# A change to a kernel

A Trainium2 kernel in raw Bass. Each change is traced through the code before it is run; then its result is given, and at the end why.

## The inputs

The reference program's inputs, by name, type and shape:

~~~text
L0_attn_x: float32 [2, 1024, 512]
L0_attn_Wq: float32 [512, 512]
L0_attn_bq: float32 [512]
L0_attn_Wk: float32 [512, 512]
L0_attn_bk: float32 [512]
L0_attn_Wv: float32 [512, 512]
L0_attn_bv: float32 [512]
L0_attn_Wg: float32 [512, 512]
L0_attn_bg: float32 [512]
L0_attn_Wo: float32 [512, 512]
L0_attn_bo: float32 [512]
L0_ffn_Wr: float32 [512, 32]
L0_ffn_Wg: float32 [32, 512, 352]
L0_ffn_Wu: float32 [32, 512, 352]
L0_ffn_Wd: float32 [32, 352, 512]
L0_ffn_Wsg: float32 [512, 1408]
L0_ffn_Wsu: float32 [512, 1408]
L0_ffn_Wsd: float32 [1408, 512]
L0_ffn_Wse: float32 [512, 1]
L0_c: float32 [2, 512]
L0_wmod: float32 [512, 3072]
~~~

## The kernel

This version passes the check below. Parts that the changes do not touch are left out, as marked.

~~~python
import concourse.bass as bass
from concourse import mybir
from contextlib import ExitStack
F32 = mybir.dt.float32
F32R = mybir.dt.float32r
BF16 = mybir.dt.bfloat16
F16 = mybir.dt.float16
I32 = mybir.dt.int32
U32 = mybir.dt.uint32
ALU = mybir.AluOpType
ACT = mybir.ActivationFunctionType
P = 128
B, T, D = 2, 1024, 512
H, DK = 16, 32
CS = 64
KC = D // P
TPB = T // P
NT = B * TPB
HG = P // DK
NG = H // HG
SW = P + HG
LN_EPS = 1e-5
DEN_EPS = 1e-6
E, TOPK, CAP = 32, 4, 64
RW = E + 2
F, FS = 352, 1408
def raw(ap):
    return ap.bitcast(F32)
# ... lines 29 to 34 left out
def wait_tile(eng, sem, j, b, d=0, per=1, k=None):
# ... lines 36 to 50 left out
def attention(nc, io, scr):
    with ExitStack() as ctx:
        def sb(name, shape, dt=F32):
            return ctx.enter_context(nc.sbuf_tensor(name, shape, dt))
# ... lines 55 to 68 left out
        NSTAGE = 3
# ... lines 70 to 81 left out
        hT = [sb(f"hT{i}", [P, 2, KC, P], F32R) for i in range(2)]
# ... lines 83 to 102 left out
        bank = [ctx.enter_context(nc.psum_tensor(f"bank{i}", [P, D], F32)) for i in range(4)]
        psS = ctx.enter_context(nc.psum_tensor("psS", [P, 2, 512], F32))
        psN = ctx.enter_context(nc.psum_tensor("psN", [P, 2, 512], F32))
        waited_pool, waited_dve, waited_sp = (io[f"waited_{e}"] for e in ("pool", "dve", "sp"))
# ... lines 107 to 153 left out
        with nc.Block() as block:
# ... lines 155 to 270 left out
                        pool.tensor_tensor(h2[bl], h2[bl], mod["sb"][:, bl, :], ALU.add).then_inc(h2_done, 1)
# ... lines 272 to 500 left out
            def _(pe):
# ... lines 502 to 529 left out
                def step(j, b):
# ... lines 531 to 538 left out
                    if real(j, b, 1):
# ... lines 540 to 542 left out
                        for c in range(2):
                            wait_tile(pe, state_done, j, b, 1, 2, c)
                            rows = slice(c * CS, (c + 1) * CS)
                            for g in range(NG):
                                last = nc.tensor.matmul(psS[:, g // 2, (g % 2) * SW:(g % 2 + 1) * SW],
# ... lines 548 to 567 left out
                    if real(j, b, 1):
# ... lines 569 to 571 left out
                        for g in range(NG):
                            last = nc.tensor.transpose(bank[3][:, g * P:(g + 1) * P], feat[bl][:, g * P:(g + 1) * P],
# ... lines 574 to 587 left out
                    if real(j, b, 1):
# ... lines 589 to 592 left out
                        for c in range(2):
                            wait_tile(pe, blocks_done, j, b, 1, 2, c + 1)
                            for g in range(NG):
                                last = nc.tensor.matmul(psN[c * CS:(c + 1) * CS, g // 2, (g % 2) * SW:(g % 2 + 1) * SW],
                                                        qT[:, g, c * CS:(c + 1) * CS], blocks[c][:, g, :],
                                                        start=True, stop=True)
                        last.then_inc(n_mm, 1)
                run_steps(pe, step)
FCH = FS // P
GROUP = 3
NGROUPS = -(-FCH // GROUP)
SUB = 4
UNITS = NT // SUB
XPU = 4
FIRST_X = 2
LAST_X = FIRST_X + E // XPU
TABLE_COLS = 8 + E + 2 * NT + P
FX = -(-F // P)
RAW_SLOTS = 4
S1 = CAP // 8
def chunks_of(g):
    return GROUP if g < NGROUPS - 1 else FCH - GROUP * (NGROUPS - 1)
def chunk_no(u, c, last):
# ... lines 616 to 666 stand in the diff
            return ctx.enter_context(nc.sbuf_tensor(name, shape, dt))
        def sem(name):
            return ctx.enter_context(nc.semaphore(name))
        logits, ident = io["logits"], io["ident"]
        FD = GROUP * D
        x2s = sb("x2s", [P, NT, D])
        gb = sb("gb", [P, B, D])
        ws = [sb(f"ws{c}", [P, 2, 3 * D], F32R) for c in range(GROUP)]
        ws_raw = sb("ws_raw", [P, 3 * D])
        hT = sb("h2T_unit", [P, SUB, 2, KC, P], F32R)
        guT = [sb(f"guT{c}", [P, 2, SUB * P], F32R) for c in range(GROUP)]
        sil = sb("sil", [P, SUB * P])
        gu = sb("gu", [P, SUB * P])
        dn_tmp = [sb(f"dn_tmp{i}", [P, D]) for i in range(2)]
        sig4 = sb("sig4", [P, SUB])
        wx_raw = sb("wx_raw", [P, RAW_SLOTS, FX * D])
        wx = [sb(f"wx_{n}", [P, 2, FX * D], F32R) for n in ("gate", "up", "down")]
        rows = [sb(f"rows{i}", [P, D]) for i in range(2)]
        xs = [sb(f"xs{i}", [P, 2, KC, P], F32R) for i in range(2)]
        low_g, low_u = sb("low_g", [CAP, F]), sb("low_u", [CAP, F])
        xg, xu = sb("xg", [CAP, F]), sb("xu", [CAP, F])
        xgu = sb("xgu", [CAP, FX * P])
        xguT = sb("xguT", [P, FX, P], F32R)
        low_y = sb("low_y", [CAP, D])
        ye = sb("ye", [CAP, D])
        sig = sb("sig", [P, NT])
        w_top = sb("w_top", [P, NT, TOPK])
        slot_top = sb("slot_top", [P, NT, TOPK], I32)
        w_now = sb("w_now", [P, TOPK])
        slot_now = sb("slot_now", [P, TOPK], I32)
        tok_of_slot = sb("tok_of_slot", [P, E // 2], I32)
        tok_now = sb("tok_now", [P, 2], I32)
        free = wx_raw[:].rearrange("p s n -> p (s n)")
        used = [0]
        def take(n):
            used[0] += n
            return free[:, used[0] - n:used[0]]
        def by_tile(ap, n=E):
            return ap.rearrange("p (t e) -> p t e", e=n)
        PE_ = NT * E
        prob = by_tile(take(PE_))
        one_hot_flat, picked_flat = take(TOPK * PE_), take(TOPK * PE_)
        one_hot = one_hot_flat.rearrange("p (t k e) -> p t k e", k=TOPK, e=E)
        picked = picked_flat.rearrange("p (t k e) -> p t k e", k=TOPK, e=E)
# ... lines 711 to 714 left out
        before = take(P // 2).bitcast(BF16)
# ... lines 716 to 730 left out
        inv_i = sb("inv_i", [P, 2, 8], I32)
        bankA = [ctx.enter_context(nc.psum_tensor(f"bankA{i}", [P, D], F32)) for i in range(2)]
        bankB = [ctx.enter_context(nc.psum_tensor(f"bankB{i}", [P, D], F32)) for i in range(2)]
        psXG = ctx.enter_context(nc.psum_tensor("psXG", [P, D], F32))
        psXU = ctx.enter_context(nc.psum_tensor("psXU", [P, D], F32))
        psT = ctx.enter_context(nc.psum_tensor("psT", [P, D], F32))
# ... lines 737 to 739 left out
        x2_in, gb_in, table_in, hT_in = sem("x2_in"), sem("gb_in"), sem("table_in"), sem("hT_in")
        wgu_in, wgu_hi, wgu_lo = sem("wgu_in"), sem("wgu_hi"), sem("wgu_lo")
        wdn_in, wdn_hi, wdn_lo = sem("wdn_in"), sem("wdn_hi"), sem("wdn_lo")
        gate_mm, up_mm, sil_done, gu_done = sem("gate_mm"), sem("up_mm"), sem("sil_done"), sem("gu_done")
        gu_hi, gu_lo = sem("gu_hi"), sem("gu_lo")
        dn_mm, dn_evac, dn_added, sig4_done = sem("dn_mm"), sem("dn_evac"), sem("dn_added"), sem("sig4_done")
        wx_in = [sem(f"wx_in{i}") for i in range(RAW_SLOTS)]
        wxg_hi, wxd_hi = sem("wxg_hi"), sem("wxd_hi")
        wxg_lo, wxd_lo = sem("wxg_lo"), sem("wxd_lo")
# ... lines 749 to 753 left out
        xd_mm, y_low, ye_add, ye_out = sem("xd_mm"), sem("y_low"), sem("ye_add"), sem("ye_out")
        slot_copied, w_copied = sem("slot_copied"), sem("w_copied")
        y_in = [[sem(f"y_in{i}{k}") for k in range(TOPK)] for i in range(2)]
        cm_step, cm_done, cb_added = sem("cm_step"), sem("cm_done"), sem("cb_added")
        r_chain, r_exp, r_pe, r_consts = sem("r_chain"), sem("r_exp"), sem("r_pe"), sem("r_consts")
        r_dve, tok_moved, out_done = sem("r_dve"), sem("tok_moved"), sem("out_done")
        waited_pool, waited_pe = io["waited_pool"], io["waited_pe"]
        ye_rows = scr["ye"].rearrange("e c d -> (e c) d")
        h2_rows = scr["h2"].rearrange("b j p d -> (b j p) d")
        h2T_tiles = scr["h2T"].rearrange("b j p n -> p (b j) n")
# ... lines 764 to 766 left out
        cm = [free[:, (8 + i) * D:(9 + i) * D] for i in range(2)]
        gu_w, down_w = slice(0, 2 * D), slice(2 * D, 3 * D)
        def raw_value(m, x):
            per_unit = 64
            return per_unit * x + sum(32 if k % 3 == 2 else 16 for k in range(m % RAW_SLOTS, m + 1, RAW_SLOTS))
        def tile_no(kind, s, r):
            return 4 * (s - 2) + r if kind == "combine4" else 2 * UNITS + 2 * s + r
        def tile_uses(kind, s, r):
            return 2 * (s - 2) + r // 2 + 1 if kind == "combine4" else UNITS + s + 1
        def tile_batch(kind, s, r):
            return 0 if kind == "combine4" else 1
        with nc.Block() as block:
            @block.sync
            def _(sp):
                sp.dma_start(tables[:], io["tables"]).then_inc(table_in, 16)
                def load_gu(n):
                    if n:
                        sp.wait_ge(wgu_lo, n)
                    sp.dma_start(ws_raw[:, gu_w], io["ws"][n][:, gu_w]).then_inc(wgu_in, 16)
                def load_down(n):
                    if n:
                        sp.wait_ge(wdn_lo, n)
                    sp.dma_start(ws_raw[:, down_w], io["ws"][n][:, down_w]).then_inc(wdn_in, 16)
                load_gu(0)
                sp.dma_start(raw(hT[:].rearrange("p i s c t -> p i (s c t)")), h2T_tiles[:, 0:SUB, :]).then_inc(hT_in, 16)
                load_down(0)
                for n in range(1, GROUP):
                    load_gu(n)
# ... lines 795 to 851 stand in the diff
                pool.memset(xgu[:, F:FX * P], 0.0).then_inc(r_consts, 1)
                pool.memset(ones, 1.0).then_inc(r_consts, 1)
                pool.wait_ge(x2_in, 16)
                def unit(g, s, kind, order):
# ... lines 856 to 862 stand in the diff
                                pool.tensor_copy(tok_now[:], tok_of_slot[:, bass.ds(x * 2, 2)]).then_inc(tok_copied, 1)
                                pool.wait_ge(tok_copied, x + 1)
                                pool.sem_inc(waited_pool, 1)
# ... lines 866 to 871 stand in the diff
                            if r == 0 and not (isinstance(u, int) and u == 0):
                                pool.wait_ge(dn_added, SUB * u)
                            if r == 0 and kind == "combine4":
                                pool.wait_ge(cb_added, tile_no(kind, s, 2) + 1)
                            if r == 0 and kind == "combine2":
                                pool.wait_ge(cb_added, tile_no(kind, s, 1) + 1)
                            pool.tensor_tensor(x2s[:, i], x2s[:, i], dn_tmp[r % 2][:], ALU.add).then_inc(dn_added, 1)
                        elif what == "fetch":
                            i = tile_no(kind, s, r)
                            if r == 0:
                                pool.wait_ge(wxg_lo, 2 + 2 * E)
                                pool.wait_ge(wxd_lo, 2 + E)
                            pool.wait_ge(cm_done, i + 1)
# ... lines 885 to 906 stand in the diff
                def split_down_w(n, c):
                    act.wait_ge(wdn_in, 16 * (n + 1))
                    nc.scalar.copy(ws[c][:, 0, down_w], ws_raw[:, down_w]).then_inc(wdn_hi, 1)
                for n in range(GROUP):
                    split_gu_w(n, n)
                    split_down_w(n, n)
                def unit(g, s, kind, order):
                    u, x = UNITS * g + s, UNITS * g + s - FIRST_X
                    e0 = x * XPU
                    for what, r in order:
                        q, e = chunk_no(u, r, g == NGROUPS - 1), e0 + r
                        if what == "gate":
                            act.wait_ge(gate_mm, q + 1)
                            if not (isinstance(q, int) and q == 0):
                                act.wait_ge(gu_done, q)
                            nc.scalar.activation(sil[:], pair[r][0][:], ACT.Silu).then_inc(sil_done, 1)
                        elif what == "up":
                            act.wait_ge(gu_done, q + 1)
                            if not (isinstance(u, int) and u == 0):
                                act.wait_ge(dn_mm, SUB * u)
                            nc.scalar.copy(guT[r][:, 0], gu[:]).then_inc(gu_hi, 1)
                        elif what == "new_gu":
                            act.wait_ge(up_mm, q + 1)
                            split_gu_w(GROUP * (g + 1) + r, r)
                        elif what == "new_down":
                            act.wait_ge(dn_mm, SUB * u)
                            split_down_w(GROUP * g + r, r)
                        elif what == "route" and r == 0:
# ... lines 935 to 946 stand in the diff
                            act.wait_ge(wx_in[slot], raw_value(3 * r + 2, x))
                            nc.scalar.copy(wx[2][:, 0], wx_raw[:, slot]).then_inc(wxd_hi, 1)
                        elif what == "rows":
                            act.wait_ge(rows_mm, 1 + 2 * x + r + 1)
# ... lines 951 to 961 stand in the diff
                            act.wait_ge(mid_mm, 1 + e + 1)
                            act.wait_ge(xd_mm, 1 + e)
                            nc.scalar.copy(xguT[:, :, 0:CAP], psT[:, 0:FX * CAP].rearrange("p (c m) -> p c m", c=FX))\
                                .then_inc(mid_hi, 1)
                        elif what == "exp_down":
# ... lines 967 to 975 stand in the diff
                               (ye_add, 1), (cm_done, 2)):
                    dve.sem_inc(s_, v_)
                links = [0]
                def link(ins):
                    links[0] += 1
                    ins.then_inc(r_chain, 1)
                    dve.wait_ge(r_chain, links[0])
                def split_gu_w(n, c):
                    dve.wait_ge(wgu_hi, n + 1)
                    nc.vector.tensor_tensor(ws[c][:, 1, gu_w], ws_raw[:, gu_w], raw(ws[c][:, 0, gu_w]), ALU.subtract)\
                        .then_inc(wgu_lo, 1)
                def split_down_w(n, c):
                    dve.wait_ge(wdn_hi, n + 1)
                    nc.vector.tensor_tensor(ws[c][:, 1, down_w], ws_raw[:, down_w], raw(ws[c][:, 0, down_w]), ALU.subtract)\
# ... lines 990 to 993 left out
                def route(r):
                    v = nc.vector
                    if r == 0:
# ... lines 997 to 999 left out
                        v.tensor_tensor(prob, logits[:, :, 0:E], small[:, 0].unsqueeze(2).broadcast_to((P, NT, E)),
                                        ALU.subtract).then_inc(r_dve, 1)
# ... lines 1002 to 1005 left out
                        for t in range(NT):
                            last = v.max(top[:, t], prob[:, t])
                        link(last)
                        for t in range(NT):
                            last = v.max_index(top_i[:, t], top[:, t], prob[:, t])
# ... lines 1011 to 1041 left out
                    elif r == 3:
# ... lines 1043 to 1047 left out
                        v.tensor_tensor(digit0, digit0, token_id.unsqueeze(2).broadcast_to((P, NT, E * S1)), ALU.mult)\
                            .then_inc(r_dve, 1)
                    else:
                        dve.wait_ge(r_pe, 2)
                        for h in range(2):
                            src = (psXG if h == 0 else psXU)[:, 0:P].rearrange("p (e c) -> p c e", c=S1)
                            link(v.tensor_tensor(inv[:, h], src, own_half.unsqueeze(1).broadcast_to((P, S1, NT)), ALU.mult))
                        link(v.tensor_reduce(inv_f[:], inv[:], axis=mybir.AxisListType.X, op=ALU.add))
                        v.tensor_copy(inv_i[:], inv_f[:]).then_inc(r_dve, 1)
                def unit(g, s, kind, order):
                    u, x = UNITS * g + s, UNITS * g + s - FIRST_X
# ... lines 1059 to 1071 stand in the diff
                            split_gu_w(GROUP * (g + 1) + r, r)
                        elif what == "new_down":
                            split_down_w(GROUP * g + r, r)
                        elif what == "down":
                            if r == 0:
                                dve.wait_ge(r_exp, 2)
                                if g == 0 and isinstance(s, int) and s == 0:
                                    dve.wait_ge(gb_in, 16)
                                else:
                                    dve.wait_ge(dn_evac, SUB * u)
                                nc.vector.tensor_copy(sig4[:], sig[:, bass.ds(s * SUB, SUB)]).then_inc(sig4_done, 1)
                                dve.wait_ge(sig4_done, u + 1)
                            dve.wait_ge(dn_mm, SUB * u + r + 1)
                            if not (isinstance(u, int) and u == 0 and r < 2):
                                dve.wait_ge(dn_added, SUB * u + r - 1)
                            nc.vector.scalar_tensor_tensor(dn_tmp[r % 2][:], down_bank[r][:], sig4[:, r:r + 1],
# ... lines 1088 to 1098 stand in the diff
                                                    ALU.subtract).then_inc(wxd_lo, 1)
                        elif what == "rows":
                            dve.wait_ge(rows_hi, 2 * x + r + 1)
# ... lines 1102 to 1112 stand in the diff
                            nc.vector.tensor_tensor(xgu[:, 0:F], xg[:], xu[:], ALU.mult).then_inc(xgu_done, 1)
                        elif what == "mid":
                            dve.wait_ge(mid_hi, e + 1)
                            nc.vector.tensor_tensor(xguT[:, :, CAP:P], psT[:, 0:FX * CAP].rearrange("p (c m) -> p c m", c=FX),
# ... lines 1117 to 1123 stand in the diff
                            nc.vector.tensor_copy(w_now[:], w_top[:, i, :]).then_inc(w_copied, 1)
                            dve.wait_ge(w_copied, i + 1)
                            dve.wait_ge(y_in[r % 2][0], 16 * tile_uses(kind, s, r))
                            if r >= 2:
                                dve.wait_ge(cb_added, i - 1)
                            nc.vector.tensor_scalar(cm[r % 2], y_buf[r % 2][0], w_now[:, 0:1], None, ALU.mult)\
                                .then_inc(cm_step, 1)
                            for k in range(1, TOPK):
                                dve.wait_ge(cm_step, TOPK * i + k)
                                dve.wait_ge(y_in[r % 2][k], 16 * tile_uses(kind, s, r))
                                nc.vector.scalar_tensor_tensor(cm[r % 2], y_buf[r % 2][k], w_now[:, k:k + 1], cm[r % 2],
                                                               ALU.mult, ALU.add).then_inc(cm_step, 1)
# ... lines 1136 to 1142 stand in the diff
                    pe.sem_inc(s_, 1)
                def product(out_, pairs):
                    passes = [(l[i], r[k]) for l, r in pairs for i, k in ((0, 0), (0, 1), (1, 0))]
                    for n, (l, r) in enumerate(passes):
                        last = nc.tensor.matmul(out_, l, r, start=n == 0, stop=n == len(passes) - 1)
                    return last
                def halves(ap, cols):
                    return ap[:, 0, cols], ap[:, 1, cols]
                def in_unit(part, c):
                    return hT[:, :, part, c, :]
                def unit(g, s, kind, order):
                    u, x = UNITS * g + s, UNITS * g + s - FIRST_X
                    e0, nch = x * XPU, chunks_of(g)
                    first = isinstance(u, int) and u == 0
                    for what, r in order:
                        q, e = chunk_no(u, r, g == NGROUPS - 1), e0 + r
                        if what in ("gate", "up"):
                            which = 0 if what == "gate" else 1
                            if what == "gate":
                                pe.wait_ge(wgu_lo, GROUP * g + r + 1)
                                if r == 0:
                                    pe.wait_ge(hT_in, 16 * (u + 1))
                            if r == 0 and not first:
                                pe.wait_ge(dn_evac, SUB * u - 1 + which)
# ... lines 1167 to 1178 left out
                        elif what == "route" and r == 1:
# ... lines 1180 to 1182 left out
                            for t in range(NT - 1):
                                left = NT - 1 - t
                                last = nc.tensor.matmul(psXG[:, (t + 1) * E:NT * E], ones,
# ... lines 1186 to 1188 left out
                        elif what == "route" and r == 3:
                            pe.wait_ge(r_dve, 3)
                            for h, ps in ((0, psXG), (1, psXU)):
                                for t in range(NT):
                                    last = nc.tensor.matmul(ps[:, 0:P], digit1[:, t, h * P:(h + 1) * P],
                                                            digit0[:, t, h * P:(h + 1) * P], start=t == 0, stop=t == NT - 1)
                            last.then_inc(r_pe, 1)
                        elif what == "rows":
# ... lines 1197 to 1199 left out
                            for c in range(KC):
                                last = nc.tensor.transpose(psT[:, c * P:(c + 1) * P], v[:, c, :], ident[:])
                            last.then_inc(rows_mm, 1)
                        elif what == "gu":
                            pe.wait_ge(rows_lo, 1 + 2 * x + r // 2 + 1)
                            pe.wait_ge(wxg_lo, 2 + 2 * (e + 1))
                            pe.wait_ge(xadd, 1 + e)
                            for c in range(KC):
                                for ps, w in ((psXG, wx[0]), (psXU, wx[1])):
                                    for part in range(2):
                                        last = nc.tensor.matmul(ps[:, 0:F], xs[r // 2][:, r % 2, c, :],
                                                                w[:, part, c * F:(c + 1) * F],
                                                                start=c == 0 and part == 0, stop=c == KC - 1 and part == 1)
                            last.then_inc(xgu_mm, 1)
                        elif what == "mid":
# ... lines 1215 to 1219 left out
                            pe.sem_inc(waited_pe, 1)
                            for c in range(FX):
                                last = nc.tensor.transpose(psT[:, c * CAP:(c + 1) * CAP], xgu[:, c * P:(c + 1) * P],
                                                           ident[0:CAP, 0:CAP])
                            last.then_inc(mid_mm, 1)
                        elif what == "exp_down":
                            pe.wait_ge(mid_lo, 1 + e + 1)
                            pe.wait_ge(wxd_lo, 2 + e + 1)
                            pe.wait_ge(ye_add, 1 + e)
                            for c in range(FX):
                                k = min(P, F - c * P)
                                for part in range(2):
# ... lines 1232 to 1238 stand in the diff
        "slots": nc.dram_tensor("slots_scratch", (E * CAP,), I32).ap(),
        "gb": nc.dram_tensor("gb_scratch", (P, B, D), F32).ap(),
        "x2": nc.dram_tensor("x2_scratch", (B, TPB, P, D), F32).ap(),
        "h2": nc.dram_tensor("h2_scratch", (B, TPB, P, D), F32).ap(),
        "h2T": nc.dram_tensor("h2T_scratch", (B, TPB, P, 2 * D), F32).ap(),
    }
    with ExitStack() as ctx:
        both = {**ins, "logits": ctx.enter_context(nc.sbuf_tensor("logits", [P, NT, RW], F32)),
                "ident": ctx.enter_context(nc.sbuf_tensor("ident", [P, P], F32))}
        for e in ("pool", "dve", "sp", "pe"):
            both[f"waited_{e}"] = ctx.enter_context(nc.semaphore(f"waited_{e}"))
        attention(nc, both, scr)
        ffn(nc, both, scr, out)
_OUTS = [((B, T, D), "float32")]
def _layout(inputs):
# ... lines 1254 to 1262 left out
    rows, cols = np.arange(P)[:, None] // DK, np.concatenate([np.arange(P) // DK, np.arange(HG)])[None]
# ... lines 1264 to 1297 left out
~~~

## The check

Each version is built for the chip and then run in the instruction-level simulator with its race detector on. The run must end, and the outputs must be finite and agree with the reference within bounds. A version can fail by a data race, a semaphore race, a deadlock, NaN or inf, wrong values, a read of memory that it has not written, or a refusal by the build. The simulator fills memory that was never written with NaN and refuses most reads of bytes that still belong to an earlier tile. The race detector takes semaphore waits and drains, with what follows from them, as order. Queue order serves between TensorE's matmuls and transposes, except in the row-tile case below; on another engine it does not order a compute instruction's write after an earlier compute instruction's read, whatever the distance. It also counts as data races, when nothing orders them, two engines on one PSUM bank and 32-partition quadrant, reads included; two matmuls from different row tiles of one tiling mode into one bank and quadrant; and two Pool instructions in which different Q7 cores both read or both write the same 16 partitions, the cores being counted from each operand's start partition. A wait on an engine's compute instruction covers its earlier compute instructions. Most reads of SBUF or PSUM bytes last written under another tensor's name are refused, padding included.

## Change 1, to the kernel above

~~~diff
--- before.py
+++ after.py
@@ -616,51 +616,91 @@
     if last:
         return GROUP * UNITS * (NGROUPS - 1) + chunks_of(NGROUPS - 1) * (u - UNITS * (NGROUPS - 1)) + c
     return GROUP * u + c
-ROUTING0 = [("gate", 0), ("up", 0), ("route", 0), ("gate", 1), ("up", 1), ("route", 1), ("gate", 2), ("up", 2),
-            ("route", 2), ("down", 0), ("down", 1), ("down", 2), ("down", 3)]
-ROUTING1 = [("gate", 0), ("route", 3), ("up", 0), ("route", 4), ("gate", 1), ("up", 1), ("gate", 2), ("up", 2),
-            ("down", 0), ("down", 1), ("down", 2), ("down", 3)]
-WITH_X = [("gather", 0), ("gather", 1), ("split_gu", 0), ("gate", 0), ("rows", 0), ("up", 0), ("split_d", 0),
-          ("gu", 0), ("split_gu", 1), ("gate", 1), ("mid", 0), ("up", 1), ("gu", 1), ("split_gu", 2),
-          ("exp_down", 0), ("split_d", 1), ("gate", 2), ("mid", 1), ("rows", 1), ("up", 2), ("gu", 2),
-          ("split_gu", 3), ("exp_down", 1), ("split_d", 2), ("down", 0), ("mid", 2), ("down", 1), ("gu", 3),
-          ("exp_down", 2), ("split_d", 3), ("down", 2), ("mid", 3), ("down", 3), ("exp_down", 3)]
-COMBINE4 = [("fetch", 0), ("gate", 0), ("up", 0), ("fetch", 1), ("combine", 0), ("gate", 1), ("up", 1), ("fetch", 2),
-            ("combine", 1), ("gate", 2), ("up", 2), ("fetch", 3), ("combine", 2), ("down", 0), ("down", 1),
-            ("down", 2), ("down", 3), ("combine", 3)]
-COMBINE2 = [("fetch", 0), ("gate", 0), ("up", 0), ("fetch", 1), ("combine", 0), ("gate", 1), ("up", 1),
-            ("combine", 1), ("down", 0), ("down", 1), ("down", 2), ("down", 3), ("store", 0)]
+def per_engine(order):
+    fine = []
+    for what, r in order:
+        fine += [("mult", r), ("gu_lo", r)] if what == "up" else [(what, r)]
+    return {"pe": order, "act": order, "pool": order, "dve": fine, "sp": [x for x in order if x[0] == "route"] + [("hT", 0)]}
+ROUTING0 = per_engine([("gate", 0), ("up", 0), ("route", 0), ("gate", 1), ("up", 1), ("route", 1), ("gate", 2),
+                       ("up", 2), ("route", 2), ("down", 0), ("down", 1), ("down", 2), ("down", 3)])
+ROUTING1 = per_engine([("gate", 0), ("route", 3), ("up", 0), ("route", 4), ("gate", 1), ("up", 1), ("gate", 2),
+                       ("up", 2), ("down", 0), ("down", 1), ("down", 2), ("down", 3)])
+for engine, items in (("sp", [("weights", 4)]), ("pool", [("gather", 0), ("gather", 1)]),
+                      ("act", [("split_g", 4), ("split_u", 4), ("split_d", 4)]),
+                      ("dve", [("split_g", 4), ("split_u", 4), ("split_d", 4)])):
+    ROUTING1[engine] = ROUTING1[engine] + items
+WITH_X = {
+    "pe": [("rows", 0), ("gate", 0), ("gu", 0), ("up", 0), ("mid", 0), ("gate", 1), ("exp_down", 0), ("gu", 1),
+           ("up", 1), ("mid", 1), ("gate", 2), ("rows", 1), ("exp_down", 1), ("gu", 2), ("up", 2), ("mid", 2),
+           ("exp_down", 2), ("down", 0), ("gu", 3), ("down", 1), ("down", 2), ("mid", 3), ("down", 3), ("exp_down", 3)],
+    "act": [("rows", 0), ("gate", 0), ("low", 0), ("split_g", 1), ("silu", 0), ("split_u", 1), ("up", 0), ("mid", 0),
+            ("gate", 1), ("exp_down", 0), ("split_d", 1), ("low", 1), ("split_g", 2), ("silu", 1), ("split_u", 2),
+            ("up", 1), ("mid", 1), ("gate", 2), ("rows", 1), ("exp_down", 1), ("split_d", 2), ("low", 2),
+            ("split_g", 3), ("silu", 2), ("split_u", 3), ("up", 2), ("mid", 2), ("exp_down", 2), ("split_d", 3),
+            ("low", 3), ("split_g", 4), ("silu", 3), ("split_u", 4), ("mid", 3), ("exp_down", 3), ("split_d", 4)],
+    "dve": [("rows", 0), ("sum", 0), ("xmul", 0), ("mult", 0), ("split_g", 1), ("mid", 0), ("gu_lo", 0), ("split_u", 1),
+            ("exp_down", 0), ("split_d", 1), ("sum", 1), ("xmul", 1), ("mult", 1), ("split_g", 2), ("mid", 1),
+            ("gu_lo", 1), ("split_u", 2), ("rows", 1), ("exp_down", 1), ("split_d", 2), ("sum", 2), ("xmul", 2),
+            ("mult", 2), ("split_g", 3), ("mid", 2), ("gu_lo", 2), ("split_u", 3), ("exp_down", 2), ("down", 0),
+            ("split_d", 3), ("sum", 3), ("xmul", 3), ("down", 1), ("split_g", 4), ("down", 2), ("mid", 3),
+            ("split_u", 4), ("down", 3), ("exp_down", 3), ("split_d", 4)],
+    "pool": [("ye_out", 0), ("ye_out", 1), ("gather", 0), ("gather", 1), ("ye_out", 2), ("down", 0), ("down", 1),
+             ("down", 2), ("down", 3), ("ye_out", 3)],
+    "sp": [("weights", 1), ("weights", 2), ("weights", 3), ("hT", 0), ("weights", 4)],
+}
+COMBINE4 = per_engine([("fetch", 0), ("gate", 0), ("up", 0), ("fetch", 1), ("combine", 0), ("gate", 1), ("up", 1),
+                       ("fetch", 2), ("combine", 1), ("gate", 2), ("up", 2), ("fetch", 3), ("combine", 2), ("down", 0),
+                       ("down", 1), ("down", 2), ("down", 3), ("combine", 3)])
+COMBINE2 = per_engine([("fetch", 0), ("gate", 0), ("up", 0), ("fetch", 1), ("combine", 0), ("gate", 1), ("up", 1),
+                       ("combine", 1), ("down", 0), ("down", 1), ("down", 2), ("down", 3)])
+def last_experts(order):
+    return {e: [x for x in items if x[0] != "gather" and x[1] != 4] for e, items in order.items()}
+def stores(order, *back):
+    first, last = [("store", n) for n in back if n], [("store", n) for n in back if not n]
+    return {**order, "sp": first + [x for x in order["sp"] if last == [] or x[0] != "hT"] + last}
+def insert(items, at, after):
+    out = []
+    for x in items:
+        new = at.get(x, [])
+        out += [x] + new if after else new + [x]
+    return out
 def with_next_group(order, chunks):
-    out = []
-    for item in order:
-        out.append(item)
-        if item[0] == "up" and item[1] < chunks:
-            out.append(("new_gu", item[1]))
-    return out
+    gu = [("new_gu", c) for c in range(chunks)]
+    sp = order["sp"]
+    if ("weights", 1) in sp:
+        sp = insert(sp, {("weights", c + 1): [gu[c]] for c in range(chunks)}, False)
+    else:
+        sp = gu + sp
+    return {**order, "act": insert(order["act"], {("up", c): [gu[c]] for c in range(chunks)}, True),
+            "dve": insert(order["dve"], {("gu_lo", c): [gu[c]] for c in range(chunks)}, True),
+            "sp": insert(sp, {("hT", 0): [("next_down", 0)]}, True)}
 def with_new_down(order, chunks):
-    out, before = [], {("up", 0): 0, ("gate", 1): 1, ("up", 1): 2}
-    for item in order:
-        if before.get(item, chunks) < chunks:
-            out.append(("new_down", before[item]))
-        out.append(item)
-    return out
-def run_units(eng, unit):
-    unit(0, 0, "routing0", ROUTING0)
-    unit(0, 1, "routing1", ROUTING1)
-    unit(0, 2, "experts", WITH_X)
-    unit(0, 3, "experts", with_next_group(WITH_X, chunks_of(1)))
-    unit(1, 0, "experts", with_new_down(WITH_X, chunks_of(1)))
+    new = [("new_down", c) for c in range(chunks)]
+    later = lambda name: {(name, c - 1): [new[c]] for c in range(1, chunks)}
+    sp = order["sp"]
+    sp = insert(sp, {("weights", c): [new[c]] for c in range(1, chunks)}, True) \
+        if ("weights", 1) in sp else new[1:] + sp
+    return {**order, "act": insert(insert(order["act"], {("up", 0): [new[0]]}, False), later("up"), True),
+            "dve": insert(insert(order["dve"], {("mult", 0): [new[0]]}, False), later("gu_lo"), True), "sp": sp}
+def run_units(eng, name, unit):
+    def run(g, s, kind, order):
+        unit(g, s, kind, order[name])
+    run(0, 0, "routing0", ROUTING0)
+    run(0, 1, "routing1", ROUTING1)
+    run(0, 2, "experts", WITH_X)
+    run(0, 3, "experts", with_next_group(WITH_X, chunks_of(1)))
+    run(1, 0, "experts", with_new_down(WITH_X, chunks_of(1)))
     with eng.Fori(1, 3) as s:
-        unit(1, s, "experts", WITH_X)
-    unit(1, 3, "experts", with_next_group(WITH_X, chunks_of(2)))
-    unit(2, 0, "experts", with_new_down(WITH_X, chunks_of(2)))
-    unit(2, 1, "experts", WITH_X)
-    unit(2, 2, "combine4", COMBINE4)
-    unit(2, 3, "combine4", with_next_group(COMBINE4, chunks_of(3)))
-    unit(3, 0, "combine2", with_new_down(COMBINE2, chunks_of(3)))
+        run(1, s, "experts", WITH_X)
+    run(1, 3, "experts", with_next_group(WITH_X, chunks_of(2)))
+    run(2, 0, "experts", with_new_down(WITH_X, chunks_of(2)))
+    run(2, 1, "experts", last_experts(WITH_X))
+    run(2, 2, "combine4", COMBINE4)
+    run(2, 3, "combine4", with_next_group(COMBINE4, chunks_of(3)))
+    run(3, 0, "combine2", with_new_down(COMBINE2, chunks_of(3)))
     with eng.Fori(1, 3) as s:
-        unit(3, s, "combine2", COMBINE2)
-    unit(3, 3, "combine2", COMBINE2)
+        run(3, s, "combine2", stores(COMBINE2, 1))
+    run(3, 3, "combine2", stores(COMBINE2, 1, 0))
 def ffn(nc, io, scr, out):
     with ExitStack() as ctx:
         def sb(name, shape, dt=F32):
@@ -795,57 +835,57 @@
                     load_down(n)
                 sp.dma_start(gb[:], scr["gb"]).then_inc(gb_in, 16)
                 sp.dma_start(x2s[:], x2_tiles).then_inc(x2_in, 16)
+                def load_expert(x, r):
+                    for m in range(3 * r, 3 * r + 3):
+                        e, slot = x * XPU + r, m % RAW_SLOTS
+                        old_e, old = x * XPU + (m - RAW_SLOTS) // 3, (m - RAW_SLOTS) % 3
+                        if not (isinstance(old_e, int) and old_e < 0):
+                            if old == 2:
+                                sp.wait_ge(wxd_lo, 2 + old_e + 1)
+                            else:
+                                sp.wait_ge(wxg_lo, 2 + 2 * old_e + old + 1)
+                        if m % 3 < 2:
+                            w = io["wg_x"] if m % 3 == 0 else io["wu_x"]
+                            sp.dma_start(wx_raw[:, slot, 0:KC * F], w[e].rearrange("(p c) f -> p (c f)", c=KC))\
+                              .then_inc(wx_in[slot], 16)
+                        else:
+                            w, full = io["wd_x"][e], F // P
+                            sp.dma_start(wx_raw[:, slot, 0:full * D].rearrange("p (c n) -> p c n", n=D),
+                                         w[0:full * P].rearrange("(c p) n -> p c n", p=P)).then_inc(wx_in[slot], 16)
+                            sp.dma_start(wx_raw[0:F - full * P, slot, full * D:FX * D], w[full * P:F])\
+                              .then_inc(wx_in[slot], 16)
                 def unit(g, s, kind, order):
                     u = UNITS * g + s
-                    if not (isinstance(u, int) and u == 0):
-                        sp.wait_ge(up_mm, chunk_no(u, 0, g == NGROUPS - 1))
-                        sp.dma_start(raw(hT[:].rearrange("p i s c t -> p i (s c t)")), h2T_tiles[:, bass.ds(s * SUB, SUB), :])\
-                          .then_inc(hT_in, 16)
-                    if kind == "routing1":
-                        sp.wait_ge(r_dve, 4)
-                        sp.dma_start(scr["slots"].rearrange("(h p c) -> p h c", h=2, p=P), inv_i[:]).then_inc(tok_moved, 16)
-                        sp.wait_ge(tok_moved, 16)
-                        with nc.allow_non_contiguous_dma("2048 slot numbers, once"):
-                            sp.dma_start(tok_of_slot[:], scr["slots"].rearrange("(n p) -> p n", p=P)).then_inc(tok_moved, 16)
-                        sp.wait_ge(tok_moved, 32)
-                    weights = [(what, GROUP * (g + 1) + c if what == "new_gu" else GROUP * g + c)
-                               for what, c in order if what in ("new_gu", "new_down")]
-                    if ("new_gu", GROUP * (g + 1)) in weights:
-                        weights.append(("new_down", GROUP * (g + 1)))
-                    elif ("new_down", GROUP * g) in weights:
-                        weights.remove(("new_down", GROUP * g))
-                    def load(what, n):
-                        (load_gu if what == "new_gu" else load_down)(n)
-                    if kind == "experts":
-                        x = u - FIRST_X
-                        for m in range(3 * XPU):
-                            if m % 3 == 0 and weights and (m or weights[0][0] == "new_gu"):
-                                load(*weights.pop(0))
-                            e, slot = x * XPU + m // 3, m % RAW_SLOTS
-                            old = m - RAW_SLOTS
-                            old_e = x * XPU + old // 3
-                            if old % 3 == 2:
-                                sp.wait_ge(wxd_lo, 2 + old_e + 1)
-                            else:
-                                sp.wait_ge(wxg_lo, 2 + 2 * old_e + old % 3 + 1)
-                            if m % 3 < 2:
-                                w = io["wg_x"] if m % 3 == 0 else io["wu_x"]
-                                sp.dma_start(wx_raw[:, slot, 0:KC * F], w[e].rearrange("(p c) f -> p (c f)", c=KC))\
-                                  .then_inc(wx_in[slot], 16)
-                            else:
-                                w, full = io["wd_x"][e], F // P
-                                sp.dma_start(wx_raw[:, slot, 0:full * D].rearrange("p (c n) -> p c n", n=D),
-                                             w[0:full * P].rearrange("(c p) n -> p c n", p=P)).then_inc(wx_in[slot], 16)
-                                sp.dma_start(wx_raw[0:F - full * P, slot, full * D:FX * D], w[full * P:F])\
-                                  .then_inc(wx_in[slot], 16)
-                    while weights:
-                        load(*weights.pop(0))
-                    if kind == "combine2":
-                        for t in ([] if isinstance(s, int) and s == 0 else [s - 1]) + ([s] if isinstance(s, int) and s == 3 else []):
+                    x = u - FIRST_X
+                    for what, r in order:
+                        if what == "route" and r == 4:
+                            sp.wait_ge(r_dve, 4)
+                            sp.dma_start(scr["slots"].rearrange("(h p c) -> p h c", h=2, p=P), inv_i[:])\
+                              .then_inc(tok_moved, 16)
+                            sp.wait_ge(tok_moved, 16)
+                            with nc.allow_non_contiguous_dma("2048 slot numbers, once"):
+                                sp.dma_start(tok_of_slot[:], scr["slots"].rearrange("(n p) -> p n", p=P))\
+                                  .then_inc(tok_moved, 16)
+                            sp.wait_ge(tok_moved, 32)
+                        elif what == "weights":
+                            load_expert(x, r)
+                        elif what == "hT":
+                            sp.wait_ge(up_mm, chunk_no(u, chunks_of(g), g == NGROUPS - 1))
+                            nxt = (s + 1) % UNITS if isinstance(s, int) else s + 1
+                            sp.dma_start(raw(hT[:].rearrange("p i s c t -> p i (s c t)")),
+                                         h2T_tiles[:, bass.ds(nxt * SUB, SUB), :]).then_inc(hT_in, 16)
+                        elif what == "new_gu":
+                            load_gu(GROUP * (g + 1) + r)
+                        elif what == "next_down":
+                            load_down(GROUP * (g + 1))
+                        elif what == "new_down":
+                            load_down(GROUP * g + r)
+                        elif what == "store":
+                            t = s - r
                             sp.wait_ge(dn_added, SUB * (UNITS * g + t + 1))
                             sp.dma_start(out_tiles[:, bass.ds(t * SUB, SUB), :], x2s[:, bass.ds(t * SUB, SUB), :])\
                               .then_inc(out_done, 16)
-                run_units(sp, unit)
+                run_units(sp, "sp", unit)
                 sp.wait_ge(out_done, 16 * UNITS)
             @block.gpsimd
             def _(pool):
@@ -856,7 +896,7 @@
                     u = UNITS * g + s
                     for what, r in order:
                         if what == "gather":
-                            x = u - FIRST_X
+                            x = u - FIRST_X + 1
                             if r == 0:
                                 pool.wait_ge(rows_mm, 1 + 2 * x)
                                 pool.wait_ge(tok_moved, 32)
@@ -866,6 +906,11 @@
                             pool.indirect_dma_start(rows[r][:], None, h2_rows,
                                                     bass.IndirectOffsetOnAxis(tok_now[:, r:r + 1], 0))\
                                 .then_inc(rows_in[r], 16)
+                        elif what == "ye_out":
+                            e = (u - FIRST_X) * XPU + r
+                            pool.wait_ge(ye_add, 1 + e + 1)
+                            pool.sem_inc(waited_pool, 1)
+                            pool.dma_start(scr["ye"][e], ye[:]).then_inc(ye_out, 16)
                         elif what == "down":
                             i = s * SUB + r
                             pool.wait_ge(dn_evac, SUB * u + r + 1)
@@ -885,22 +930,16 @@
                             if r:
                                 pool.wait_ge(y_in[1 - r % 2][TOPK - 1], 16 * tile_uses(kind, s, r - 1))
                             pool.tensor_copy(slot_now[:], slot_top[:, i, :]).then_inc(slot_copied, 1)
-                            pool.wait_ge(ye_out, 16 * (E + 1))
+                            pool.wait_ge(ye_out, 16 * E)
                             pool.wait_ge(slot_copied, i + 1)
                             pool.sem_inc(waited_pool, 1)
                             for k in range(TOPK):
                                 pool.indirect_dma_start(y_buf[r % 2][k], None, ye_rows,
                                                         bass.IndirectOffsetOnAxis(slot_now[:, k:k + 1], 0))\
                                     .then_inc(y_in[r % 2][k], 16)
-                        elif what == "combine":
-                            i = tile_no(kind, s, r)
-                            pool.wait_ge(cm_done, 3 + i)
-                            pool.wait_ge(dn_added, SUB * u + (SUB if r == 3 else 0))
-                            pool.tensor_tensor(x2s[:, i], x2s[:, i], cm[r % 2], ALU.add).then_inc(cb_added, 1)
-                run_units(pool, unit)
+                run_units(pool, "pool", unit)
             @block.scalar
             def _(act):
-                act.sem_inc(ye_out, 16)
                 def split_gu_w(n, c):
                     act.wait_ge(wgu_in, 16 * (n + 1))
                     nc.scalar.copy(ws[c][:, 0, gu_w], ws_raw[:, gu_w]).then_inc(wgu_hi, 1)
@@ -935,12 +974,12 @@
                             act.wait_ge(r_dve, 1)
                             nc.scalar.activation(prob, prob, ACT.Exp).then_inc(r_exp, 1)
                             nc.scalar.activation(sig[:], logits[:, :, E], ACT.Sigmoid).then_inc(r_exp, 1)
-                        elif what == "split_gu":
+                        elif what in ("split_g", "split_u"):
+                            i = 0 if what == "split_g" else 1
+                            slot = (3 * r + i) % RAW_SLOTS
                             act.wait_ge(xgu_mm, 1 + e)
-                            for i in range(2):
-                                act.wait_ge(wx_in[(3 * r + i) % RAW_SLOTS], raw_value(3 * r + i, x))
-                                nc.scalar.copy(wx[i][:, 0, 0:KC * F], wx_raw[:, (3 * r + i) % RAW_SLOTS, 0:KC * F])\
-                                    .then_inc(wxg_hi, 1)
+                            act.wait_ge(wx_in[slot], raw_value(3 * r + i, x))
+                            nc.scalar.copy(wx[i][:, 0, 0:KC * F], wx_raw[:, slot, 0:KC * F]).then_inc(wxg_hi, 1)
                         elif what == "split_d":
                             act.wait_ge(xd_mm, 1 + e)
                             slot = (3 * r + 2) % RAW_SLOTS
@@ -951,11 +990,12 @@
                             act.wait_ge(xgu_mm, 1 + e0)
                             nc.scalar.copy(xs[r][:].rearrange("p h c m -> p c h m")[:, :, :, 0:CAP],
                                            psT[:].rearrange("p (c h m) -> p c h m", c=KC, h=2)).then_inc(rows_hi, 1)
-                        elif what == "gu":
+                        elif what == "low":
                             act.wait_ge(xgu_mm, 1 + e + 1)
                             act.wait_ge(xadd, 1 + e)
                             nc.scalar.copy(low_g[:], psXG[CAP:P, 0:F]).then_inc(xlow, 1)
                             nc.scalar.copy(low_u[:], psXU[CAP:P, 0:F]).then_inc(xlow, 1)
+                        elif what == "silu":
                             act.wait_ge(xsum, e + 1)
                             nc.scalar.activation(xg[:], xg[:], ACT.Silu).then_inc(xsil, 1)
                         elif what == "mid":
@@ -967,9 +1007,7 @@
                             act.wait_ge(xd_mm, 1 + e + 1)
                             act.wait_ge(ye_add, 1 + e)
                             nc.scalar.copy(low_y[:], psY[CAP:P, :]).then_inc(y_low, 1)
-                            act.wait_ge(ye_add, 1 + e + 1)
-                            act.dma_start(scr["ye"][e], ye[:]).then_inc(ye_out, 16)
-                run_units(act, unit)
+                run_units(act, "act", unit)
             @block.vector
             def _(dve):
                 for s_, v_ in ((wxg_lo, 2), (wxd_lo, 2), (rows_lo, 1), (xadd, 1), (xgu_done, 1), (mid_lo, 1),
@@ -1059,13 +1097,14 @@
                     e0 = x * XPU
                     for what, r in order:
                         q, e = chunk_no(u, r, g == NGROUPS - 1), e0 + r
-                        if what == "up":
+                        if what == "mult":
                             dve.wait_ge(up_mm, q + 1)
                             dve.wait_ge(sil_done, q + 1)
                             if not (isinstance(q, int) and q == 0):
                                 dve.wait_ge(gu_hi, q)
                                 dve.wait_ge(gu_lo, q)
                             nc.vector.tensor_tensor(gu[:], sil[:], pair[r][1][:], ALU.mult).then_inc(gu_done, 1)
+                        elif what == "gu_lo":
                             dve.wait_ge(gu_hi, q + 1)
                             nc.vector.tensor_tensor(guT[r][:, 1], gu[:], raw(guT[r][:, 0]), ALU.subtract).then_inc(gu_lo, 1)
                         elif what == "new_gu":
@@ -1088,11 +1127,11 @@
                                                            gb[:, s // 2, :], ALU.mult, ALU.mult).then_inc(dn_evac, 1)
                         elif what == "route":
                             route(r)
-                        elif what == "split_gu":
-                            for i in range(2):
-                                dve.wait_ge(wxg_hi, 2 * e + i + 1)
-                                nc.vector.tensor_tensor(wx[i][:, 1, 0:KC * F], wx_raw[:, (3 * r + i) % RAW_SLOTS, 0:KC * F],
-                                                        raw(wx[i][:, 0, 0:KC * F]), ALU.subtract).then_inc(wxg_lo, 1)
+                        elif what in ("split_g", "split_u"):
+                            i = 0 if what == "split_g" else 1
+                            dve.wait_ge(wxg_hi, 2 * e + i + 1)
+                            nc.vector.tensor_tensor(wx[i][:, 1, 0:KC * F], wx_raw[:, (3 * r + i) % RAW_SLOTS, 0:KC * F],
+                                                    raw(wx[i][:, 0, 0:KC * F]), ALU.subtract).then_inc(wxg_lo, 1)
                         elif what == "split_d":
                             dve.wait_ge(wxd_hi, e + 1)
                             nc.vector.tensor_tensor(wx[2][:, 1], wx_raw[:, (3 * r + 2) % RAW_SLOTS], raw(wx[2][:, 0]),
@@ -1102,11 +1141,12 @@
                             v = xs[r][:].rearrange("p h c m -> p c h m")
                             nc.vector.tensor_tensor(v[:, :, :, CAP:P], psT[:].rearrange("p (c h m) -> p c h m", c=KC, h=2),
                                                     raw(v[:, :, :, 0:CAP]), ALU.subtract).then_inc(rows_lo, 1)
-                        elif what == "gu":
+                        elif what == "sum":
                             dve.wait_ge(xlow, 2 * e + 2)
                             dve.wait_ge(xgu_done, 1 + e)
                             nc.vector.tensor_tensor(xg[:], psXG[0:CAP, 0:F], low_g[:], ALU.add).then_inc(xsum, 1)
                             nc.vector.tensor_tensor(xu[:], psXU[0:CAP, 0:F], low_u[:], ALU.add).then_inc(xadd, 1)
+                        elif what == "xmul":
                             dve.wait_ge(xsil, e + 1)
                             dve.wait_ge(xadd, 1 + e + 1)
                             dve.wait_ge(mid_mm, 1 + e)
@@ -1117,7 +1157,8 @@
                                                     raw(xguT[:, :, 0:CAP]), ALU.subtract).then_inc(mid_lo, 1)
                         elif what == "exp_down":
                             dve.wait_ge(y_low, e + 1)
-                            dve.wait_ge(ye_out, 16 * (1 + e))
+                            if not (isinstance(e, int) and e == 0):
+                                dve.wait_ge(ye_out, 16 * e)
                             nc.vector.tensor_tensor(ye[:], psY[0:CAP, :], low_y[:], ALU.add).then_inc(ye_add, 1)
                         elif what == "combine":
                             i = tile_no(kind, s, r)
@@ -1136,7 +1177,10 @@
                             dve.wait_ge(cm_step, TOPK * (i + 1))
                             nc.vector.tensor_tensor(cm[r % 2], cm[r % 2], gb[:, tile_batch(kind, s, r), :], ALU.mult)\
                                 .then_inc(cm_done, 1)
-                run_units(dve, unit)
+                            dve.wait_ge(cm_done, 3 + i)
+                            dve.wait_ge(dn_added, SUB * u)
+                            nc.vector.tensor_tensor(x2s[:, i], x2s[:, i], cm[r % 2], ALU.add).then_inc(cb_added, 1)
+                run_units(dve, "dve", unit)
             @block.tensor
             def _(pe):
                 for s_ in (rows_mm, xgu_mm, mid_mm, xd_mm):
@@ -1232,7 +1276,7 @@
                                     last = nc.tensor.matmul(psY[:], xguT[0:k, c, :], wx[2][0:k, part, c * D:(c + 1) * D],
                                                             start=c == 0 and part == 0, stop=c == FX - 1 and part == 1)
                             last.then_inc(xd_mm, 1)
-                run_units(pe, unit)
+                run_units(pe, "pe", unit)
 def adaln_block(nc, ins, out):
     scr = {
         "ye": nc.dram_tensor("ye_scratch", (E, CAP, D), F32).ap(),
~~~

### Trace

1. Hunks in order.
 - Schedules: one item list per engine; "up" becomes `mult`/`gu_lo` on the vector engine, expert splits become `split_g`/`split_u`, and index 4 means the next unit's expert 0.
 - sync: `load_expert`, hT prefetched for the next unit, `next_down`, `store`.
 - gpsimd: gather runs one unit ahead; it takes over the `ye_out` DMA; its `combine` is removed; the fetch wait becomes `16 * E`.
 - scalar: the initial `ye_out` increment and the ye DMA go; `low`/`silu` are separate.
 - vector: `mult`/`gu_lo`, `sum`/`xmul`, a new ye wait, and the x2s combine add.
 - tensor: only the order changes.

2. hT prefetch. One load in the prologue, then one per unit 0 to 14, because `stores(COMBINE2, 1, 0)` drops it in unit 15. PE's `wait_ge(hT_in, 16 * (u + 1))` therefore peaks at 256 = 16 loads. The overwrite waits for `chunk_no(u, chunks_of(g), ...)`: unit 1 gives 6, unit 12 gives 36+0+2 = 38. The last up follows every gate in each PE list, so it covers all readers. `nxt` wraps 3 to 0. Closed by the up_mm wait.

3. Expert loads. Unit 1, r=4, x=-1: m = 12, 13, 14; e=0; slots 0, 1, 2; old_e = -2, -1, -1, so no wait. Does this overwrite router scratch in wx_raw? Sync first passes `sp.wait_ge(r_dve, 4)`, the final route increment, and that vector step had waited for r_pe 2. Closed.
 Counts: `raw_value(12, -1)` = -64+16+16+32+16 = 16; `raw_value(14, -1)` = -64+96 = 32, both DMAs of the down matrix.
 Middle unit, r=1: m=3 reuses slot 3 of the previous unit's down 3; m=4 and 5 wait for the lows of expert e0's gate and up. r=4: waits on d2, g3, u3. Each reload waits for the low split, which itself waited for the high split. Only one load per slot is outstanding.

4. wx buffers. `split_g` on scalar waits `xgu_mm >= 1+e`; for e=0 the initial increment meets it, and for r=4 it means gu 3 is complete. wx[2] is guarded by xd_mm. The low half waits on wxg_hi. Totals reach 2+64 and 2+32, as the fetch waits require; `last_experts` drops index 4 and the gathers at x=7.

5. Early gather. Unit 1 uses x=0: rows_mm >= 1 and tok_moved >= 32. A later unit uses x+1, so the wait is 1+2(x+1): both rows transposes of the present unit are done. That frees rows[0], rows[1] and tok_now before `tensor_copy(tok_now...)`. `tok_copied` counts x+1 in turn. PE's own rows waits are left out, but its counts per x do not move: one DMA per x and r.

6. ye. Vector writes ye for e after `ye_out >= 16*e`, which is e completed stores; e=0 needs none. gpsimd issues after `ye_add >= e+2`, counting the initial 1. Full DMA multiples, one outstanding. Fetch asks for 16*32 = 512, all of them. The removed initial 16 is taken out of both waits. Closed.

7. Does the combine add on vector race with gpsimd's down adds on x2s? Unit 10: combine tiles 0–3, down tiles 8–11. Unit 11: 4–7 against 12–15. Units 12, 13, 14: combine 8/9, 10/11, 12/13 against down 0–3, 4–7, 8–11. Unit 15: combine 14, 15, down 12–15, where gpsimd waits `cb_added >= tile_no(kind, s, 1) + 1` = 16. Earlier adds to the same tile are covered by `dve.wait_ge(dn_added, SUB * u)`. The removed extra SUB for r=3 concerned tiles 3 and 7, which that unit's downs do not touch.

8. cm reuse: vector now both reads cm in the add and rewrites it two tiles later, and queue order does not protect a write after a read. For r >= 2 there is `cb_added >= i-1`. For r < 2, say i=5 rewriting cm[1] after the add of i=3: `dve.wait_ge(w_copied, i + 1)` waits on a vector copy issued after that add, and so covers it. The add's own input waits `cm_done >= 3+i` (2 initial plus i+1). Closed.

9. Output store. t waits `dn_added` 4*(12+t+1). gpsimd's downs there first waited `cb_added >= 10+2t`: t=0 gives 10 (needs 4), t=2 gives 14 (needs 12), t=3 gives 16. Stores of t=0,1 in the loop, 2 and 3 in unit 15: four, matching `16 * UNITS`.

10. Vector and scalar buffers. gu: `mult` waits gu_hi and gu_lo at q, and every `gu_lo` precedes the next `mult`. guT's low half waits gu_hi, after scalar's `dn_mm` wait. sum waits xlow and xgu_done; psXG is rewritten by PE only after xadd, which followed scalar's low reads. psT: rows and mid keep the former relative order (rows0, mid0, mid1, rows1, mid2, mid3). The left-out gate and rows waits remain count-based; gate 1 still follows up 0 and its dn_evac wait.

11. Deadlock, expert unit. PE gate0, gu0 release scalar gate0, low0; vector sum0; scalar split_g1 needs only gu0 and weights 1, then silu0; vector xmul0, mult0; scalar up0, mid0; vector mid0, gu_lo0, split_u1. PE exp_down 0, gu1 then have their inputs. Tail: xmul3 needs silu3, behind split_g4, needing weights 4, behind hT (up2, already issued) and d2, g3, u3 (all earlier on vector). Vector down2 needs gpsimd down0, behind ye_out 2, which needs exp_down 2, ahead of down0 on vector. gather needs rows 1, which is earlier. No cycle.

12. Deadlock, group changes. Sync `new_gu` 1 before weights 2 needs vector new_gu 0 after gu_lo0, none of which needs weights 2. `next_down` waits for a split done units earlier. `new_down` 0: scalar after split_u1, vector after xmul0 and before mult0; scalar's split_u1 needs only gu0 and weights 1. new_down 1 precedes weights 2, whose m=8 waits for split_u1 behind it on vector; the load comes first. The two-chunk case puts new_down 1 ahead of hT and waits only on new_down 0. Closed.

13. Legality: the moved add is fp32 SBUF at partition 0 on the vector engine. The ye store is a plain DMA, which the Trainium skill lets gpsimd issue. No memory grows.

14. The riskiest new access is the vector combine add to x2s and its cm reuse, closed by the `dn_added`, `cb_added` and `w_copied` waits. The left-out PE waits are the residual doubt. No fault follows from the printed lines; a pass is forecast.

Verdict before the run: it passes the check (chance of passing: 83 in 100).

### Result

The version failed with a data race.

~~~text
RaceCondition: Single-core race (core 0)
WRITE(slot_now) without proper synchronization with prior op READ(slot_now) that updates y_in10 to 32, but this WRITE only waited on y_in10 >= 16.
Prior Instruction I-3509 :  PL DMACopy out=[dt.float32@wx_raw_set+2048:[[6144, 128], [1, 512]]] in=[dt.float32@ye_scratch_set:[[512, 2048], [1, 512]], dt.int32@slot_now_set:[[4, 128], [1, 1]], R[Pool_last_index_3507]] queue=qPoolDynamic mode=Copy oob_is_err=True cce_op=AluOpType.bypass single_packet=False ant_dge_precooked=False  update:S[y_in10]+=16
Current Instruction I-3532 :  PL TensorCopy wait:S[cm_done]>=5 out=[dt.int32@slot_now_set:[[4, 128], [1, 4]]] in=[dt.int32@slot_top_set+16:[[64, 128], [1, 4]]]  update:S[slot_copied]++1
~~~

## Trying a fix

The reader I-3509 raises `y_in10` to 32, the second use of `y_in[1][0]`: tile 3's fetch in unit 10. The writer I-3532 waits `cm_done >= 5` and reads `slot_top` at offset 16, so it is tile 4 at r = 0 in unit 11. There `if r:` skips the `y_in` wait, and five counts, two initial, cover only tiles 0 to 2. The known 16 is tile 1's. Removing gpsimd's `combine` took away its `cm_done >= 3 + i`, six for tile 3, which covered that fetch through vector's waits. Every unit-opening fetch after tile 0 has this gap, combine2's too. With the one `slot_now`, the repair must put the previous tile's completion before the copy. Raising the printed `cm_done` wait by one at r = 0 serves both kinds; a `y_in` wait would need per-kind counts.

~~~diff
--- before.py
+++ after.py
@@ -927,5 +927,5 @@
                                 pool.wait_ge(wxg_lo, 2 + 2 * E)
                                 pool.wait_ge(wxd_lo, 2 + E)
-                            pool.wait_ge(cm_done, i + 1)
+                            pool.wait_ge(cm_done, i + 2 if r == 0 else i + 1)
                             if r:
                                 pool.wait_ge(y_in[1 - r % 2][TOPK - 1], 16 * tile_uses(kind, s, r - 1))
~~~

At r = 0 the wait now counts tiles 0 to i - 1; vector's `y_in` waits precede each `cm_done`, so all four reads of `slot_now` are ordered. Tile 0 asks for two, the initial count. The last combine of a unit needs only fetches and adds that gpsimd has already issued, so no cycle appears. Within a unit the old `y_in` wait remains. The remaining risk is a later fault in units 11 to 15, around `x2s` or the stores. Chance of passing: 85 in 100.

The patched version passed the check.

The pass confirms that the race is gone; the patched version was not run on a chip. The patch cures it with more order than needed: tiles 4 and 8 now wait for the previous tile's combine, as the removed wait made them do, where a wait for the completion of that tile's fetch would be enough. "Every unit-opening fetch" is false: tiles 10, 12, 14 were covered by `cb_added`. "Per-kind counts" is false: `16 * (tile_uses(kind, s, r) - 1)` fits both. "Needs only fetches and adds" omits PE's `dn_mm`.

## Why change 1 failed

The deciding rule is the check's: a DMA that reads an index list holds it until its completion is known through a wait or an explicit drain on Pool, and Pool's queue order does not put a later write after that read. Before the change, the wait ahead of Pool's last combine carried this order into the next unit.

On a chip (not run) harm is unclear: Pool's down adds lie between the gathers and the copy.

The trace in hindsight. No step visited `slot_now`. Step 1 noted that gpsimd's `combine` is removed, and step 7 asked what that did to `x2s`; of the waits that Pool lost, it discussed only the `dn_added` one with its extra `SUB` for r = 3. Step 8 then checked `cm`. Neither asked what else the removed wait ordered on Pool, namely everything Pool issued after it, the next unit's fetch included.

The printed code shows it. The new COMBINE4 puts `("combine", 3)` last, which on Pool now does nothing, and the next unit opens with `("fetch", 0)`, where `if r:` supplies no wait.

The same gap recurs from tile 7 to 8 (no run showed it): unit 11's down adds wait only for `cb_added` 7, which stops at tile 6. At the later combine2 boundaries it does not: Pool's first down add waits for `cb_added` to reach `tile_no(kind, s, 1) + 1`, which covers the unit's last tile.

Step 14 called the vector add the riskiest access. Its statement that no fault follows from the printed lines was false: the fault lay on the engine that lost the work, and the patched version adds order only there.

To carry over. When a change moves an instruction to another engine, list the waits the old engine loses and check each later read or write there that relied on them, for example at the start of the next unit, where a conditional wait may be skipped.
